# A change to a kernel

A Trainium2 kernel in Tile. Each change is traced through the code before it is run; then its result is given, and at the end why.

## The inputs

From the reference program:

~~~python
kernel_name = 'mk_cond_seq_d4_seqx_r4_7ec04a'
~~~

The reference program's inputs, by name, type and shape:

~~~text
x: float32 [4, 512, 256]
condB_gatescore: float32 [4]
itok_B_0_15: int32 [4]
itok_B_0_7: int32 [4]
itok_B_34_63: int32 [4]
fside_Bx16xSxS_0: float32 [4, 16, 512, 512]
mask_Bx1xSxS_bk0: bool [4, 1, 512, 512]
L0_cond_Wq: float32 [256, 256]
L0_cond_bq: float32 [256]
L0_cond_Wk: float32 [256, 256]
L0_cond_bk: float32 [256]
L0_cond_Wv: float32 [256, 256]
L0_cond_bv: float32 [256]
L0_cond_Wo: float32 [256, 256]
L0_cond_bo: float32 [256]
L0_cond_W1: float32 [256, 1024]
L0_cond_b1: float32 [1024]
L0_cond_W2: float32 [1024, 256]
L0_cond_b2: float32 [256]
L0_cond_gamma1: float32 [256]
L0_cond_beta1: float32 [256]
L0_cond_gamma2: float32 [256]
L0_cond_beta2: float32 [256]
L1_cond_down_W: float32 [64, 256]
L1_cond_down_b: float32 [64]
L1_cond_up_W: float32 [256, 64]
L1_cond_up_b: float32 [256]
L1_cond_expert_W: float32 [16, 64, 64]
L1_cond_expert_b: float32 [16, 64]
L1_cond_domain_emb: float32 [16, 64]
L1_cond_ln_gamma: float32 [256]
L1_cond_ln_beta: float32 [256]
L2_cond_Wi: float32 [8, 256, 1024]
L2_cond_bi: float32 [8, 1024]
L2_cond_Wo: float32 [8, 1024, 256]
L2_cond_bo: float32 [8, 256]
L2_cond_gamma: float32 [8, 256]
L2_cond_beta: float32 [8, 256]
L3_cond_W_ada: float32 [256, 512]
L3_cond_b_ada: float32 [512]
L3_cond_Wq: float32 [256, 256]
L3_cond_bq: float32 [256]
L3_cond_Wk: float32 [256, 256]
L3_cond_bk: float32 [256]
L3_cond_Wv: float32 [256, 256]
L3_cond_bv: float32 [256]
L3_cond_Wo: float32 [256, 256]
L3_cond_bo: float32 [256]
L3_cond_W1: float32 [256, 1024]
L3_cond_b1: float32 [1024]
L3_cond_W2: float32 [1024, 256]
L3_cond_b2: float32 [256]
L3_cond_g2: float32 [256]
L3_cond_beta2: float32 [256]
~~~

## The kernel

This version passes the check below.

~~~python
import math
from contextlib import ExitStack
import numpy as np
import concourse.bass as bass
import concourse.tile as tile
from concourse import mybir
from concourse.masks import make_identity
from concourse._compat import with_exitstack
F32 = mybir.dt.float32
F32R = mybir.dt.float32r
BF16 = mybir.dt.bfloat16
I32 = mybir.dt.int32
U8 = mybir.dt.uint8
AF = mybir.ActivationFunctionType
ALU = mybir.AluOpType
AX = mybir.AxisListType
B, T, D, H, DH, FF = 4, 512, 256, 16, 16, 1024
P = 128
NT = T // P
KT = D // P
FC = FF // P
A = 64
NEG = -1.0e30
LOOK, LAG = 3, 2
MARKS = []
@with_exitstack
def kernel_body(ctx, tc, I, out):
    nc = tc.nc
    sb = ctx.enter_context(tc.tile_pool(name="sb", bufs=1))
    psp = ctx.enter_context(tc.tile_pool(name="psp", bufs=1, space=bass.MemoryType.PSUM))
    drp = ctx.enter_context(tc.tile_pool(name="drp", bufs=1, space=bass.MemoryType.DRAM))
    cnt = [0]
    MARKS.clear()
    def mark(l):
        MARKS.append((nc.get_next_instruction_name(), l))
    def uid(s):
        cnt[0] += 1
        return f"{s}_{cnt[0]}"
    def st(shape, dt, tag, bufs=1):
        return sb.tile(shape, dt, tag=tag, name=uid(tag), bufs=bufs)
    def pt(shape, tag, bufs):
        return psp.tile(shape, F32, tag=tag, name=uid(tag), bufs=bufs)
    def mm_bank():
        return pt([P, 512], "mm", 2)
    ident = st([P, P], F32, "ident")
    make_identity(nc, ident)
    negid = st([P, P], BF16, "negid")
    nc.scalar.mul(negid, ident, NEG)
    one1 = st([1, 1], F32, "one1")
    nc.gpsimd.memset(one1, 1.0)
    mhalf = st([P, NT], F32, "mhalf")
    nc.gpsimd.memset(mhalf, -0.5)
    cmask = st([P, T], BF16, "cmask")
    nc.gpsimd.memset(cmask, 0.0)
    nc.gpsimd.affine_select(
        cmask[:, T - P :], cmask[:, T - P :], [[-1, P]], ALU.is_ge, NEG, base=0, channel_multiplier=1
    )
    def col_load(src, n, tag):
        t = st([P, n], F32, tag)
        nc.sync.dma_start(t, src.rearrange("(n p) -> p n", p=P))
        return t
    def row_bcast(src, n, tag, bufs=1):
        t = st([P, n], F32, tag, bufs)
        nc.sync.dma_start(t, src.partition_broadcast(P))
        return t
    def split(hi, lo, src):
        nc.vector.tensor_copy(hi, src)
        nc.vector.tensor_tensor(lo, src, hi.bitcast(F32), ALU.subtract)
    def dh(ap):
        return ap.rearrange("p (h d) -> p d h", d=DH)
    def mm3(o, l, r, start, stop):
        nc.tensor.matmul(o, l[0], r[0], start=start, stop=False)
        nc.tensor.matmul(o, l[0], r[1], start=False, stop=False)
        nc.tensor.matmul(o, l[1], r[0], start=False, stop=stop)
    def sl(pair, *idx):
        return tuple(t[idx] for t in pair)
    def load_w(src, k, n, tag, gamma=None, scale=None, hook=None, perm=False):
        raw = st([P, 1024], F32, "wst", 2)
        rv = raw[:, : k * n].rearrange("p (k n) -> p k n", n=n)
        nc.sync.dma_start(rv, src)
        if hook is not None:
            hook(rv)
        if gamma is not None:
            for kk in range(k):
                nc.vector.tensor_scalar(
                    rv[:, kk], rv[:, kk], gamma[:, kk : kk + 1], 1.0 if scale is None else scale, ALU.mult, ALU.mult
                )
        elif scale is not None:
            nc.vector.tensor_scalar(rv, rv, scale, None, ALU.mult)
        hi = st([P, k, n], F32R, tag + "h")
        lo = st([P, k, n], F32R, tag + "l")
        if perm:
            for kk in range(k):
                split(*(t[:, kk].rearrange("p (d h) -> p d h", d=DH) for t in (hi, lo)), dh(rv[:, kk]))
        else:
            split(hi, lo, rv)
        return hi, lo
    def fold_cols(rv, beta, bias_row, tag, scale, perm):
        br = st([1, 2, D], F32, "rowt", 1)
        nc.sync.dma_start(br[:, 0], bias_row.rearrange("(o n) -> o n", o=1))
        r = br[:, 1]
        rp = r.rearrange("p (d h) -> p d h", d=DH) if perm else r
        bp = dh(br[:, 0]) if perm else br[:, 0]
        if beta is not None:
            ps = mm_bank()
            for kk in range(KT):
                nc.tensor.matmul(ps[:1, :D], beta[:, kk : kk + 1], rv[:, kk], start=kk == 0, stop=kk == KT - 1)
            nc.vector.tensor_tensor(rp, dh(ps[:1, :D]) if perm else ps[:1, :D], bp, ALU.add)
        else:
            nc.vector.tensor_copy(rp, bp)
        ps = mm_bank()
        for f in range(KT):
            nc.tensor.matmul(ps[:, f : f + 1], r[:, f * P : (f + 1) * P], one1, start=True, stop=True)
        o = st([P, KT], F32, tag)
        nc.vector.tensor_scalar(o, ps[:, :KT], scale, None, ALU.mult)
        return o
    def fold_row(rv, k, beta, bias_b, tag):
        ps = mm_bank()
        for kk in range(k):
            nc.tensor.matmul(
                ps[:, :D], beta[:, kk : kk + 1].to_broadcast([P, P]), rv[:, kk, :], start=kk == 0, stop=kk == k - 1
            )
        o = st([P, D], F32, tag)
        nc.vector.tensor_tensor(o, ps[:, :D], bias_b, ALU.add)
        return o
    def ln_stats(x, eps):
        s6 = st([P, NT, 6], F32, "s6", 2)
        mv = st([P, NT, 2], F32, "mv", 3)
        for i in range(NT):
            nc.vector.bn_stats(s6[:, i], x[:, i])
            nc.vector.bn_aggr(mv[:, i], s6[:, i])
        ve = st([P, NT], F32, "ve", 2)
        nc.vector.tensor_scalar(ve, mv[:, :, 1], eps, None, ALU.add)
        rs = st([P, NT], F32, "rs", 3)
        nc.gpsimd.tensor_tensor(rs, ve, mhalf, ALU.pow)
        return mv, rs
    def ln_plain(x, eps):
        mv, rs = ln_stats(x, eps)
        h = st([P, NT, D], F32, "act", 2)
        for i in range(NT):
            nc.gpsimd.tensor_scalar(h[:, i], x[:, i], mv[:, i, 0:1], rs[:, i : i + 1], ALU.subtract, ALU.mult)
        return h
    def ln_affine(h, x, eps, gam, bet):
        mv, rs = ln_stats(x, eps)
        for i in range(NT):
            nc.vector.scalar_tensor_tensor(h[:, i], x[:, i], mv[:, i, 0:1], gam, ALU.subtract, ALU.mult)
            nc.vector.scalar_tensor_tensor(h[:, i], h[:, i], rs[:, i : i + 1], bet, ALU.mult, ALU.add)
    def trans_split(h):
        hi = st([P, KT, T], F32R, "hTh", 2)
        lo = st([P, KT, T], F32R, "hTl", 2)
        for k in range(KT):
            ps = mm_bank()
            for i in range(NT):
                nc.tensor.transpose(ps[:, i * P : (i + 1) * P], h[:, i, k * P : (k + 1) * P], ident)
            nc.scalar.copy(hi[:, k], ps)
            nc.vector.tensor_tensor(lo[:, k], ps, hi[:, k].bitcast(F32), ALU.subtract)
        return hi, lo
    vaug = []
    for j in range(2):
        v = st([P, NT, 18, 17], F32, f"vaug{j}")
        nc.gpsimd.memset(v, 0.0)
        nc.gpsimd.memset(v[:, :, 0:16, 16:17], 1.0)
        vaug.append(v)
    vcount = [0]
    def qkv(hT, W):
        scr = []
        for n, (w, bcol) in enumerate(((W["q"], W["bq"]), (W["k"], W["bk"]))):
            s = drp.tile([3, D, T], BF16, tag=f"scr{n}", name=uid("scr"), bufs=2)
            for f in range(KT):
                ps = mm_bank()
                for k in range(KT):
                    mm3(ps, sl(w, slice(None), k, slice(f * P, (f + 1) * P)), sl(hT, slice(None), k), k == 0, k == KT - 1)
                hml = st([P, 3, T], BF16, "qk", 1)
                r1 = st([P, T], F32, "g", 2)
                nc.scalar.activation(hml[:, 0], ps, AF.Identity, bias=bcol[:, f : f + 1])
                nc.vector.scalar_tensor_tensor(r1, ps, bcol[:, f : f + 1], hml[:, 0], ALU.add, ALU.subtract)
                nc.gpsimd.tensor_scalar(hml[:, 1], r1, 1.0, None, ALU.mult)
                nc.vector.tensor_tensor(hml[:, 2], r1, hml[:, 1], ALU.subtract)
                nc.sync.dma_start(s[:, f * P : (f + 1) * P, :].rearrange("c p t -> p c t"), hml)
            scr.append(s)
        va = vaug[vcount[0] % 2]
        vcount[0] += 1
        for i in range(NT):
            ps = mm_bank()
            for k in range(KT):
                mm3(ps[:, :D], sl(hT, slice(None), k, slice(i * P, (i + 1) * P)), sl(W["v"], slice(None), k), k == 0, k == KT - 1)
            nc.scalar.copy(va[:, i, 0:16, 0:16], ps[:, :D].rearrange("p (h d) -> p h d", d=DH))
        return scr[0], scr[1], va
    def attention(qkva, W, causal, bias=None, mask=None):
        qs, ks, va = qkva
        vflat = va.rearrange("p i h e -> p i (h e)")
        ctxt = st([P, NT, D], F32, "ctx", 1)
        stacks, avs_, scs, PTs, pss = {}, {}, {}, {}, {}
        def load_stack(f):
            qst = st([96, 8, T], BF16, "qst", 1)
            kst = st([96, 8, T], BF16, "kst", 1)
            qv, kv = (z.rearrange("c (d h) t -> (c d) h t", h=H)[:, 8 * f : 8 * f + 8] for z in (qs, ks))
            for r0, c in ((0, 0), (16, 0), (32, 0), (48, 1), (64, 1), (80, 2)):
                nc.sync.dma_start(qst[r0 : r0 + 16], qv[16 * c : 16 * c + 16])
            for r0, n in ((0, 48), (48, 32), (80, 16)):
                nc.sync.dma_start(kst[r0 : r0 + n], kv[:n])
            stacks[f] = (qst, kst)
        def nk_of(i):
            return i + 1 if causal else NT
        def first(t):
            g, i, hh = t
            if (g % 2, i, hh) == (0, 0, 0):
                load_stack(g // 2)
            if hh % 2 == 0:
                sc2 = st([P, 2, T], F32, "stage", 5)
                if bias is not None:
                    h0 = 4 * g + hh
                    nc.sync.dma_start(sc2, bias[h0 : h0 + 2, i * P : (i + 1) * P, :].rearrange("h q k -> q h k"))
                scs[t] = sc2[:, 0]
                scs[(g, i, hh + 1)] = sc2[:, 1]
            sc = scs[t]
            qst, kst = stacks[g // 2]
            h8 = 4 * (g % 2) + hh
            w = nk_of(i) * P
            ps = pt([P, 512], "s", 2)
            if mask is not None:
                nc.tensor.matmul(ps, negid, mask[:, i], start=True, stop=False)
            nc.tensor.matmul(
                ps[:, :w], qst[:, h8, i * P : (i + 1) * P], kst[:, h8, :w], start=mask is None, stop=True
            )
            add = cmask[:, T - w :] if causal else sc
            mx = st([P, 1], F32, "mx", 5)
            nc.vector.tensor_tensor_reduce(sc[:, :w], ps[:, :w], add, -1.0, 3.0e38, ALU.add, ALU.min, accum_out=mx)
            nc.gpsimd.tensor_scalar(sc[:, :w], sc[:, :w], -1.0, mx, ALU.mult, ALU.add)
        def second(t):
            g, i, hh = t
            sc = scs.pop(t)
            nk = nk_of(i)
            PT = st([P, NT, P], F32, "PT", 6)
            PTs[t] = PT
            pp = pt([P, 512], "pt", 2)
            for c in range(nk):
                nc.tensor.transpose(pp[:, c * P : (c + 1) * P], sc[:, c * P : (c + 1) * P], ident)
            nc.scalar.activation(PT[:, :nk].rearrange("p c q -> p (c q)"), pp[:, : nk * P], AF.Exp)
        def third(g, i):
            if i == 0:
                avs_[g] = pt([P, 512], "av", 1)
            av = avs_[g]
            nk = nk_of(i)
            for c in range(nk):
                for hh in range(4):
                    h = 4 * g + hh
                    nc.tensor.matmul(
                        av[32 * hh : 32 * hh + 32, i * P : (i + 1) * P],
                        vflat[:, c, 17 * h : 17 * h + 32],
                        PTs[(g, i, hh)][:, c],
                        start=c == 0, stop=c == nk - 1, tile_position=(0, 32 * hh),
                    )
            if i < NT - 1:
                return
            avs = st([P, T], F32, "avs", 1)
            nc.scalar.copy(avs, av)
            ps = pt([P, 512], "pt", 2)
            for i in range(NT):
                nc.tensor.transpose(ps[:, i * P : (i + 1) * P], avs[:, i * P : (i + 1) * P], ident)
            pv = ps.rearrange("p (i h e) -> p i h e", i=NT, h=4)
            rc = st([P, NT, 4, 1], F32, "rc", 2)
            nc.vector.reciprocal(rc, pv[:, :, :, 16:17])
            for i in range(NT):
                nc.vector.tensor_tensor(
                    ctxt[:, i, 64 * g : 64 * g + 64].rearrange("p (h d) -> p h d", d=DH),
                    pv[:, i, :, 0:16],
                    rc[:, i].to_broadcast([P, 4, DH]),
                    ALU.mult,
                )
        todo = [(g, i, hh) for g in range(4) for i in range(NT) for hh in range(4)]
        for n in range(len(todo) + LOOK + LAG):
            if n < len(todo):
                first(todo[n])
            if 0 <= n - LOOK < len(todo):
                second(todo[n - LOOK])
            m = n - LOOK - LAG
            if 0 <= m < len(todo) and m % 4 == 3:
                third(*todo[m][:2])
        return ctxt
    def proj_tok(lT, w, i, k_list):
        ps = mm_bank()
        n = len(k_list)
        for x, k in enumerate(k_list):
            mm3(ps[:, :D], sl(lT, slice(None), k, slice(i * P, (i + 1) * P)), sl(w, slice(None), k), x == 0, x == n - 1)
        return ps[:, :D]
    def ffn(hT, w1, w2, b1, kind, finish):
        pend = []
        def second(half, cc, gh, gl):
            if cc == 0:
                accs[half] = pt([P, 2, D], "acc", 1)
            acc = accs[half]
            for u in range(2):
                c = 2 * cc + u
                wh, wl = w2[c // 4][0][:, c % 4], w2[c // 4][1][:, c % 4]
                for i in range(2):
                    o = acc[:, i]
                    ts_ = slice(i * P, (i + 1) * P)
                    beg, end = c == 0 and i == 0, c == FC - 1
                    nc.tensor.matmul(o, gh[:, u, ts_], wh, start=beg, stop=False, skip_group_check=True)
                    nc.tensor.matmul(o, gh[:, u, ts_], wl, start=False, stop=False, skip_group_check=True)
                    nc.tensor.matmul(o, gl[:, u, ts_], wh, start=False, stop=end, skip_group_check=True)
            if cc == FC // 2 - 1:
                for i in range(2):
                    finish(2 * half + i, acc[:, i])
        accs = {}
        for half in range(2):
            tk = slice(half * 256, half * 256 + 256)
            for cc in range(FC // 2):
                ps = mm_bank().rearrange("p (u t) -> p u t", u=2)
                for u in range(2):
                    c = 2 * cc + u
                    cs = slice((c % 4) * P, (c % 4 + 1) * P)
                    for k in range(KT):
                        mm3(ps[:, u], sl(w1[c // 4], slice(None), k, cs), sl(hT, slice(None), k, tk), k == 0, k == KT - 1)
                g = st([P, 2, 256], F32, "g", 2)
                gh = st([P, 2, 256], F32R, "gh", 2)
                gl = st([P, 2, 256], F32R, "gl", 2)
                if kind == "gelu":
                    for u in range(2):
                        nc.scalar.activation(g[:, u], ps[:, u], AF.Gelu, bias=b1[:, 2 * cc + u : 2 * cc + u + 1])
                else:
                    z = st([P, 2, 256], F32, "z", 1)
                    for u in range(2):
                        c = 2 * cc + u
                        nc.scalar.activation(g[:, u], ps[:, u], AF.Tanh, bias=b1[1][:, c : c + 1], scale=0.851)
                        nc.scalar.activation(z[:, u], ps[:, u], AF.Identity, bias=b1[0][:, c : c + 1])
                    nc.gpsimd.tensor_scalar(g, g, 1.0, 1.0, ALU.mult, ALU.add)
                    nc.vector.tensor_tensor(g, z, g, ALU.mult)
                nc.scalar.copy(gh, g)
                nc.vector.tensor_tensor(gl, g, gh.bitcast(F32), ALU.subtract)
                pend.append((half, cc, gh, gl))
                if len(pend) > 1:
                    second(*pend.pop(0))
        second(*pend.pop(0))
    w2d = lambda a, k: a.rearrange("(k p) n -> p k n", p=P)
    W0 = {}
    def prep_attn(pre, Wd, gamma, beta):
        mark("prep")
        bo = row_bcast(I[f"{pre}_bo"], D, "z")
        r = {}
        for c, sc in (("q", 0.25), ("k", None), ("v", None)):
            def hook(rv):
                r["b"] = fold_cols(rv, beta, I[f"{pre}_b{c}"], f"A_fb{c}", sc or 1.0, c != "v")
            Wd[c] = load_w(w2d(I[f"{pre}_W{c}"], KT), KT, D, f"A_W{c}", gamma, sc, hook, c != "v")
            Wd["b" + c] = r["b"]
        bvf = r["b"]
        def hooko(rv):
            r["o"] = fold_row(rv, KT, bvf, bo, "A_fbo")
        Wd["o"] = load_w(w2d(I[f"{pre}_Wo"], KT), KT, D, "A_Wo", None, None, hooko)
        Wd["bo"] = r["o"]
    def load_ffn(src1, src2, gamma, hook=None, scale2=None):
        w1, w2 = [], []
        for n in range(2):
            raw = st([P, 1024], F32, "wst", 2)
            rv = raw.rearrange("p (k n) -> p k n", n=FF // 2)
            nc.sync.dma_start(rv, src1[:, :, n * 512 : n * 512 + 512])
            if hook is not None:
                hook(rv, n)
            if gamma is not None:
                for k in range(KT):
                    nc.vector.tensor_scalar(rv[:, k], rv[:, k], gamma[:, k : k + 1], None, ALU.mult)
            w1.append((st([P, KT, FF // 2], F32R, "F1h", 3), st([P, KT, FF // 2], F32R, "F1l", 3)))
            split(*w1[-1], rv)
            raw = st([P, 1024], F32, "wst", 2)
            r2 = raw.rearrange("p (k n) -> p k n", n=D)
            nc.sync.dma_start(r2, src2[:, 4 * n : 4 * n + 4])
            if scale2 is not None:
                nc.vector.tensor_scalar(r2, r2, scale2, None, ALU.mult)
            w2.append((st([P, FC // 2, D], F32R, "F2h", 2), st([P, FC // 2, D], F32R, "F2l", 2)))
            split(*w2[-1], r2)
        return w1, w2
    def prep_ffn(pre, Wd, gamma, beta, sig):
        mark("prep")
        b1 = col_load(I[f"{pre}_b1"], FC, "F_b1")
        def hook(rv, n):
            ps = mm_bank()
            for f in range(4):
                for kk in range(KT):
                    nc.tensor.matmul(
                        ps[:, f : f + 1], rv[:, kk, f * P : (f + 1) * P], beta[:, kk : kk + 1],
                        start=kk == 0, stop=kk == KT - 1,
                    )
            nc.vector.tensor_tensor(b1[:, 4 * n : 4 * n + 4], ps[:, :4], b1[:, 4 * n : 4 * n + 4], ALU.add)
        Wd["w1"], Wd["w2"] = load_ffn(
            w2d(I[f"{pre}_W1"], KT), w2d(I[f"{pre}_W2"], FC), gamma, hook, 0.5 if sig else None
        )
        if sig:
            b17 = st([P, FC], F32, "F_b17")
            nc.vector.tensor_scalar(b17, b1, 0.851, None, ALU.mult)
            Wd["b1"] = (b1, b17)
        else:
            Wd["b1"] = b1
        Wd["b2"] = row_bcast(I[f"{pre}_b2"], D, "F_b2")
    X, XA, Q, C = {}, {}, {}, {}
    gate = row_bcast(I["condB_gatescore"], B, "gate")
    def l0_pre(b):
        mark(f"l0pre.{b}")
        x = st([P, NT, D], F32, "X", 4)
        nc.sync.dma_start(x, I["x"][b].rearrange("(i p) d -> p i d", p=P))
        h = ln_plain(x, 1e-5)
        hT = trans_split(h)
        X[b] = x
        Q[b] = qkv(hT, W0)
    def l0_att(b):
        mark(f"l0att.{b}")
        C[b] = attention(Q[b], W0, True)
    def l0_post(b):
        mark(f"wo.{b}")
        x, c = X[b], C[b]
        cT = trans_split(c)
        x1 = st([P, NT, D], F32, "act", 2)
        for i in range(NT):
            ps = proj_tok(cT, W0["o"], i, range(KT))
            nc.vector.tensor_tensor(x1[:, i], ps, W0["bo"], ALU.add)
            nc.gpsimd.tensor_tensor(x1[:, i], x[:, i], x1[:, i], ALU.add)
        XA[b] = x1
    def l0_ffn(b):
        mark(f"l0_ffn.{b}")
        x, x1 = X[b], XA[b]
        hT = trans_split(ln_plain(x1, 1e-5))
        for i in range(NT):
            nc.gpsimd.tensor_tensor(x1[:, i], x1[:, i], x[:, i], ALU.subtract)
            nc.gpsimd.tensor_tensor(x1[:, i], x1[:, i], W0["b2"], ALU.add)
        def finish(i, acc):
            nc.vector.tensor_tensor(x1[:, i], acc, x1[:, i], ALU.add)
            nc.vector.scalar_tensor_tensor(x[:, i], x1[:, i], gate[:, b : b + 1], x[:, i], ALU.mult, ALU.add)
        ffn(hT, W0["w1"], W0["w2"], W0["b1"], "gelu", finish)
    W1 = {}
    def prep_l1():
        mark("prep")
        raw = st([P, 1024], F32, "wst", 2)
        dw = raw[:A, :D]
        nc.sync.dma_start(dw, I["L1_cond_down_W"])
        ps = mm_bank()
        for k in range(KT):
            nc.tensor.transpose(ps[:, k * A : (k + 1) * A], dw[:, k * P : (k + 1) * P], ident[:A, :A])
        dwt = st([P, KT, A], F32, "g", 2)
        nc.scalar.copy(dwt, ps[:, : KT * A].rearrange("p (k a) -> p k a", a=A))
        W1["down"] = (st([P, KT, A], F32R, "dwh"), st([P, KT, A], F32R, "dwl"))
        split(*W1["down"], dwt)
        raw = st([P, 1024], F32, "wst", 2)
        uw = raw[:, : KT * A].rearrange("p (k a) -> p k a", a=A)
        nc.sync.dma_start(uw, I["L1_cond_up_W"].rearrange("(k p) a -> p k a", p=P))
        ps = mm_bank()
        for k in range(KT):
            nc.tensor.transpose(ps[:A, k * P : (k + 1) * P], uw[:, k], ident)
        uwt = st([A, D], F32, "g", 2)
        nc.scalar.copy(uwt, ps[:A, :D])
        W1["up"] = (st([A, D], F32R, "uwh"), st([A, D], F32R, "uwl"))
        split(*W1["up"], uwt)
        db = st([A, 1], F32, "db")
        nc.sync.dma_start(db, I["L1_cond_down_b"].rearrange("(a o) -> a o", o=1))
        W1["db"] = db
        W1["ub"] = row_bcast(I["L1_cond_up_b"], D, "ub")
        W1["g"] = row_bcast(I["L1_cond_ln_gamma"], D, "l1g")
        W1["be"] = row_bcast(I["L1_cond_ln_beta"], D, "l1b")
        ids = st([A, B], I32, "ids")
        nc.sync.dma_start(ids, I["itok_B_0_15"].partition_broadcast(A))
        idf = st([A, B], F32, "idf")
        nc.vector.tensor_copy(idf, ids)
        ge = st([A, B], F32, "ge")
        nc.vector.tensor_scalar(ge, idf, 0.0, None, ALU.is_ge)
        val = st([A, B], F32, "val")
        nc.vector.tensor_scalar(val, idf, 15.0, None, ALU.is_le)
        nc.vector.tensor_tensor(val, val, ge, ALU.mult)
        inv = st([A, B], F32, "inv")
        nc.vector.tensor_scalar(inv, val, -1.0, 1.0, ALU.mult, ALU.add)
        idc = st([1, B], I32, "idc")
        nc.vector.tensor_scalar(idc, ids[0:1], 0, 15, ALU.max, ALU.min)
        W1["ex"] = []
        for b in range(B):
            rv = nc.sync.value_load(idc[0:1, b : b + 1], min_val=0, max_val=15)
            ew = st([A, A], F32, "ew", 1)
            nc.sync.dma_start(ew, I["L1_cond_expert_W"][bass.ds(rv, 1)].rearrange("e o a -> (e o) a"))
            eb = st([A, 2], F32, "eb", 1)
            nc.sync.dma_start(eb[:, 0:1], I["L1_cond_expert_b"][bass.ds(rv, 1)].rearrange("e a -> a e"))
            nc.sync.dma_start(eb[:, 1:2], I["L1_cond_domain_emb"][bass.ds(rv, 1)].rearrange("e a -> a e"))
            ps = mm_bank()
            nc.tensor.transpose(ps[:A, :A], ew, ident[:A, :A])
            we = st([A, A], F32, "we", 1)
            nc.vector.tensor_scalar(we, ident[:A, :A], inv[:, b : b + 1], None, ALU.mult)
            nc.vector.scalar_tensor_tensor(we, ps[:A, :A], val[:, b : b + 1], we, ALU.mult, ALU.add)
            pair = (st([A, A], F32R, f"weh{b}"), st([A, A], F32R, f"wel{b}"))
            split(*pair, we)
            bb = st([A, 1], F32, f"ebb{b}")
            nc.vector.scalar_tensor_tensor(bb, eb[:, 0:1], val[:, b : b + 1], eb[:, 1:2], ALU.mult, ALU.add)
            W1["ex"].append((pair, bb))
    def l1(b):
        mark(f"l1.{b}")
        x = X[b]
        xT = trans_split(x)
        ps = mm_bank()
        for k in range(KT):
            mm3(ps[:A], sl(W1["down"], slice(None), k), sl(xT, slice(None), k), k == 0, k == KT - 1)
        g = st([P, T], F32, "g", 2)
        nc.scalar.activation(g[:A], ps[:A], AF.Gelu, bias=W1["db"])
        gh = st([P, T], F32R, "gh", 2)
        gl = st([P, T], F32R, "gl", 2)
        split(gh[:A], gl[:A], g[:A])
        pair, bb = W1["ex"][b]
        ps = mm_bank()
        mm3(ps[:A], pair, (gh[:A], gl[:A]), True, True)
        gh2 = st([P, T], F32R, "gh", 2)
        gl2 = st([P, T], F32R, "gl", 2)
        nc.scalar.activation(gh2[:A], ps[:A], AF.Identity, bias=bb)
        nc.vector.scalar_tensor_tensor(gl2[:A], ps[:A], bb, gh2[:A].bitcast(F32), ALU.add, ALU.subtract)
        xr = st([P, NT, D], F32, "act", 2)
        for i in range(NT):
            nc.gpsimd.tensor_tensor(xr[:, i], x[:, i], W1["ub"], ALU.add)
            ps = mm_bank()
            ts_ = slice(i * P, (i + 1) * P)
            mm3(ps[:, :D], (gh2[:A, ts_], gl2[:A, ts_]), W1["up"], True, True)
            nc.vector.tensor_tensor(xr[:, i], ps[:, :D], xr[:, i], ALU.add)
        ln_affine(x, xr, 1e-5, W1["g"], W1["be"])
    W2 = {}
    def prep_l2_idx():
        ids = st([1, B], I32, "ids2")
        nc.sync.dma_start(ids, I["itok_B_0_7"].rearrange("(o b) -> o b", o=1))
        nc.vector.tensor_scalar(ids, ids, 0, 7, ALU.max, ALU.min)
        W2["ids"] = ids
    def l2(b):
        mark(f"l2.{b}")
        x = X[b]
        rv = nc.sync.value_load(W2["ids"][0:1, b : b + 1], min_val=0, max_val=7)
        dsl = bass.ds(rv, 1)
        w1, w2 = load_ffn(
            I["L2_cond_Wi"][dsl].rearrange("e (k p) n -> p (e k) n", p=P),
            I["L2_cond_Wo"][dsl].rearrange("e (k p) n -> p (e k) n", p=P),
            None,
        )
        b1 = st([P, FC], F32, "E_b1", 2)
        nc.sync.dma_start(b1, I["L2_cond_bi"][dsl].rearrange("e (n p) -> p (e n)", p=P))
        rows = st([P, 3, D], F32, "E_rows", 1)
        for n, nm in enumerate(("bo", "gamma", "beta")):
            nc.sync.dma_start(rows[:, n], I[f"L2_cond_{nm}"][dsl].rearrange("e d -> (e d)").partition_broadcast(P))
        xT = trans_split(x)
        xr = st([P, NT, D], F32, "act", 2)
        for i in range(NT):
            nc.gpsimd.tensor_tensor(xr[:, i], x[:, i], rows[:, 0], ALU.add)
        def finish(i, acc):
            nc.vector.tensor_tensor(xr[:, i], acc, xr[:, i], ALU.add)
        ffn(xT, w1, w2, b1, "gelu", finish)
        ln_affine(x, xr, 1e-12, rows[:, 1], rows[:, 2])
    W3 = {}
    half = D // 2
    freqs = np.exp(np.arange(half, dtype=np.float32) * np.float32(-math.log(10000.0) / (half - 1))).astype(np.float32)
    def prep_ada():
        mark("prep")
        fr = st([P, 1], F32, "fr")
        io = st([P, 1], F32, "io")
        nc.sync.dma_start(fr, I["freqs"].rearrange("(p o) -> p o", o=1))
        ids = st([P, B], I32, "ids3")
        nc.sync.dma_start(ids, I["itok_B_34_63"].partition_broadcast(P))
        tf = st([P, B], F32, "tf")
        nc.vector.tensor_copy(tf, ids)
        q0 = st([P, B], F32, "q0")
        qh = st([P, B], BF16, "q0h")
        ql = st([P, B], F32, "q0l")
        nc.vector.tensor_scalar(q0, tf, 0.01, None, ALU.mult)
        nc.vector.tensor_copy(qh, q0)
        nc.vector.tensor_tensor(ql, q0, qh, ALU.subtract)
        nc.vector.scalar_tensor_tensor(tf, qh, -100.0, tf, ALU.mult, ALU.add)
        nc.vector.scalar_tensor_tensor(tf, ql, -100.0, tf, ALU.mult, ALU.add)
        nc.vector.scalar_tensor_tensor(tf, tf, 0.01, q0, ALU.mult, ALU.add)
        nc.vector.tensor_scalar(tf, tf, 4000.0, None, ALU.mult)
        e = st([P, B], F32, "e3")
        nc.vector.tensor_scalar(e, tf, fr, None, ALU.mult)
        s = st([P, 2, B], F32, "s3")
        ni = st([P, B], I32, "ni")
        nf = st([P, B], F32, "nf")
        y = st([P, B], F32, "y3")
        C1 = 6.28125
        C2 = float(np.float32(2 * math.pi - C1))
        C3 = float(2 * math.pi - C1 - float(np.float32(2 * math.pi - C1)))
        for n in range(2):
            nc.vector.tensor_scalar(y, e, 1.0 / (2 * math.pi), 0.25 * n, ALU.mult, ALU.add)
            nc.vector.tensor_copy(ni, y)
            nc.vector.tensor_copy(nf, ni)
            nc.vector.scalar_tensor_tensor(y, nf, -C1, e, ALU.mult, ALU.add)
            nc.vector.scalar_tensor_tensor(y, nf, -C2, y, ALU.mult, ALU.add)
            nc.vector.scalar_tensor_tensor(y, nf, -C3, y, ALU.mult, ALU.add)
            if n:
                nc.vector.tensor_scalar(y, y, math.pi / 2, None, ALU.add)
            nc.vector.tensor_scalar(nf, y, math.pi, -2 * math.pi, ALU.is_gt, ALU.mult)
            nc.vector.tensor_tensor(y, y, nf, ALU.add)
            nc.vector.tensor_scalar(nf, y, -math.pi, 2 * math.pi, ALU.is_lt, ALU.mult)
            nc.vector.tensor_tensor(y, y, nf, ALU.add)
            nc.vector.tensor_scalar(y, y, 3.14159, -3.14159, ALU.min, ALU.max)
            nc.scalar.activation(s[:, n], y, AF.Sin)
        th = st([P, 2, B], F32, "th3")
        nc.scalar.activation(th, s, AF.Tanh, scale=0.5)
        nc.vector.tensor_scalar(th, th, 0.5, 0.5, ALU.mult, ALU.add)
        nc.vector.tensor_tensor(s, s, th, ALU.mult)
        W3["emb"] = s
    def ada(b):
        raw = st([P, 1024], F32, "wst", 2)
        wa = raw[:, : KT * 2 * D].rearrange("p (k n) -> p k n", n=2 * D)
        nc.sync.dma_start(wa, w2d(I["L3_cond_W_ada"], KT))
        bb = st([P, 2 * D], F32, "g", 2)
        nc.sync.dma_start(bb, I["L3_cond_b_ada"].partition_broadcast(P))
        ps = mm_bank()
        for k in range(KT):
            nc.tensor.matmul(ps, W3["emb"][:, k, b : b + 1].to_broadcast([P, P]), wa[:, k], start=k == 0, stop=k == KT - 1)
        ss = st([P, 2, D], F32, "z", 1)
        nc.vector.tensor_tensor(ss.rearrange("p n d -> p (n d)"), ps, bb, ALU.add)
        nc.vector.tensor_scalar(ss[:, 0], ss[:, 0], 1.0, None, ALU.add)
        return ss
    def l3_pre(b):
        mark(f"l3pre.{b}")
        ss = ada(b)
        x = X[b]
        ln_affine(x, x, 1e-5, ss[:, 0], ss[:, 1])
        hT = trans_split(x)
        Q[b] = qkv(hT, W3)
    def l3_att(b):
        mark(f"l3att.{b}")
        m8 = st([P, NT, T // 4], I32, "qk", 1)
        nc.sync.dma_start(m8, I["mask_Bx1xSxS_bk0"][b, 0].rearrange("(i p) k -> p i k", p=P))
        mk = st([P, NT, T], BF16, "mk", 1)
        nc.vector.tensor_copy(mk.rearrange("p i k -> p (i k)"), m8.rearrange("p i k -> p (i k)").bitcast(U8))
        C[b] = attention(Q[b], W3, False, I["fside_Bx16xSxS_0"][b], mk)
    def l3_post(b):
        mark(f"wo.{b}")
        x, c = X[b], C[b]
        cT = trans_split(c)
        for i in range(NT):
            nc.gpsimd.tensor_tensor(x[:, i], x[:, i], W3["bo"], ALU.add)
            ps = proj_tok(cT, W3["o"], i, range(KT))
            nc.vector.tensor_tensor(x[:, i], ps, x[:, i], ALU.add)
    def l3_ffn(b):
        mark(f"l3_ffn.{b}")
        x = X[b]
        hT = trans_split(ln_plain(x, 1e-5))
        for i in range(NT):
            nc.gpsimd.tensor_tensor(x[:, i], x[:, i], W3["b2"], ALU.add)
        def finish(i, acc):
            nc.vector.tensor_tensor(x[:, i], acc, x[:, i], ALU.add)
            nc.sync.dma_start(out[b, i * P : (i + 1) * P, :], x[:, i])
        ffn(hT, W3["w1"], W3["w2"], W3["b1"], "sig", finish)
    cols = {k: col_load(I[k], KT, k) for k in (
        "L0_cond_gamma1", "L0_cond_beta1", "L0_cond_gamma2", "L0_cond_beta2", "L3_cond_g2", "L3_cond_beta2")}
    prep_attn("L0_cond", W0, cols["L0_cond_gamma1"], cols["L0_cond_beta1"])
    l0_pre(0)
    l0_att(0)
    l0_pre(1)
    prep_ffn("L0_cond", W0, cols["L0_cond_gamma2"], cols["L0_cond_beta2"], False)
    prep_ada()
    prep_l1()
    prep_l2_idx()
    l0_att(1)
    l0_post(0)
    l0_ffn(0)
    l0_pre(2)
    l0_att(2)
    l0_post(1)
    l0_ffn(1)
    l0_pre(3)
    l0_att(3)
    l0_post(2)
    l0_ffn(2)
    l0_post(3)
    prep_attn("L3_cond", W3, None, None)
    l0_ffn(3)
    l1(0)
    l2(0)
    l3_pre(0)
    for b in range(B):
        l3_att(b)
        if b < B - 1:
            l1(b + 1)
            l2(b + 1)
            l3_pre(b + 1)
        else:
            prep_ffn("L3_cond", W3, cols["L3_cond_g2"], cols["L3_cond_beta2"], True)
        l3_post(b)
    for b in range(B):
        l3_ffn(b)
_INS = [
    "x", "condB_gatescore", "itok_B_0_15", "itok_B_0_7", "itok_B_34_63", "fside_Bx16xSxS_0", "mask_Bx1xSxS_bk0",
    *[f"L0_cond_{n}" for n in ("Wq", "bq", "Wk", "bk", "Wv", "bv", "Wo", "bo", "W1", "b1", "W2", "b2",
                               "gamma1", "beta1", "gamma2", "beta2")],
    *[f"L1_cond_{n}" for n in ("down_W", "down_b", "up_W", "up_b", "expert_W", "expert_b", "domain_emb",
                               "ln_gamma", "ln_beta")],
    *[f"L2_cond_{n}" for n in ("Wi", "bi", "Wo", "bo", "gamma", "beta")],
    *[f"L3_cond_{n}" for n in ("W_ada", "b_ada", "Wq", "bq", "Wk", "bk", "Wv", "bv", "Wo", "bo", "W1", "b1",
                               "W2", "b2", "g2", "beta2")],
]
def kernel(**inputs):
    import concourse.bacc as bacc
    from concourse.bass_utils import run_bass_kernel_spmd
    nc = bacc.Bacc("TRN2", target_bir_lowering=False, num_devices=1)
    half = D // 2
    arrays = {n: np.ascontiguousarray(inputs[n]) for n in _INS}
    arrays["mask_Bx1xSxS_bk0"] = arrays["mask_Bx1xSxS_bk0"].view(np.int32)
    arrays["freqs"] = np.exp(
        np.arange(half, dtype=np.float32) * np.float32(-math.log(10000.0) / (half - 1))
    ).astype(np.float32)
    I = {}
    feed = {}
    for n, a in arrays.items():
        feed[f"in_{n}_dram"] = a
        I[n] = nc.dram_tensor(f"in_{n}_dram", a.shape, mybir.dt.from_np(a.dtype), kind="ExternalInput").ap()
    out = nc.dram_tensor("out_0_dram", (B, T, D), F32, kind="ExternalOutput").ap()
    with tile.TileContext(nc) as tc:
        kernel_body(tc, I, out)
    r = run_bass_kernel_spmd(nc, [feed], core_ids=[0])
    return r.results[0]["out_0_dram"]
~~~

## The check

Each version is built for the chip and then run in the instruction-level simulator with its race detector on. The run must end, and the outputs must be finite and agree with the reference within bounds. A version can fail by a data race, a semaphore race, a deadlock, NaN or inf, wrong values, a read of memory that it has not written, or a refusal by the build. The simulator fills memory that was never written with NaN and refuses most reads of bytes that still belong to an earlier tile. Tile gives a tile its slot at its first write; tiles of one tag take their slots in the order in which the code first writes them, while other ready work may be reordered; a deadlock over slots is found when the kernel is built.

## Change 1, to the kernel above

~~~diff
--- before.py
+++ after.py
@@ -22,6 +22,7 @@
 A = 64
 NEG = -1.0e30
 LOOK, LAG = 3, 2
+AHEAD = 0
 MARKS = []
 @with_exitstack
 def kernel_body(ctx, tc, I, out):
@@ -96,7 +97,7 @@
             split(hi, lo, rv)
         return hi, lo
     def fold_cols(rv, beta, bias_row, tag, scale, perm):
-        br = st([1, 2, D], F32, "rowt", 1)
+        br = st([1, 2, D], F32, "g", 2)
         nc.sync.dma_start(br[:, 0], bias_row.rearrange("(o n) -> o n", o=1))
         r = br[:, 1]
         rp = r.rearrange("p (d h) -> p d h", d=DH) if perm else r
@@ -123,6 +124,14 @@
         o = st([P, D], F32, tag)
         nc.vector.tensor_tensor(o, ps[:, :D], bias_b, ALU.add)
         return o
+    def spill(b):
+        xs = drp.tile([T, D], F32, tag="xs", name=uid("xs"), bufs=4)
+        nc.sync.dma_start(xs.rearrange("(i p) d -> p i d", p=P), X[b])
+        X[b] = xs
+    def fetch(b):
+        x = st([P, NT, D], F32, "X", 3)
+        nc.sync.dma_start(x, X[b].rearrange("(i p) d -> p i d", p=P))
+        X[b] = x
     def ln_stats(x, eps):
         s6 = st([P, NT, 6], F32, "s6", 2)
         mv = st([P, NT, 2], F32, "mv", 3)
@@ -170,7 +179,7 @@
                 ps = mm_bank()
                 for k in range(KT):
                     mm3(ps, sl(w, slice(None), k, slice(f * P, (f + 1) * P)), sl(hT, slice(None), k), k == 0, k == KT - 1)
-                hml = st([P, 3, T], BF16, "qk", 1)
+                hml = st([P, 3, T], BF16, "qk", 2)
                 r1 = st([P, T], F32, "g", 2)
                 nc.scalar.activation(hml[:, 0], ps, AF.Identity, bias=bcol[:, f : f + 1])
                 nc.vector.scalar_tensor_tensor(r1, ps, bcol[:, f : f + 1], hml[:, 0], ALU.add, ALU.subtract)
@@ -186,88 +195,162 @@
                 mm3(ps[:, :D], sl(hT, slice(None), k, slice(i * P, (i + 1) * P)), sl(W["v"], slice(None), k), k == 0, k == KT - 1)
             nc.scalar.copy(va[:, i, 0:16, 0:16], ps[:, :D].rearrange("p (h d) -> p h d", d=DH))
         return scr[0], scr[1], va
-    def attention(qkva, W, causal, bias=None, mask=None):
+    kstk = []
+    for j in range(2):
+        k_ = st([99, 4, T], BF16, f"kst{j}")
+        nc.gpsimd.memset(k_[96:99], 1.0)
+        kstk.append(k_)
+    kcount = [0]
+    def load_stack(qs, ks, g):
+        qst = st([99, 4, T], BF16, "qst", 2)
+        kst = kstk[kcount[0] % 2]
+        kcount[0] += 1
+        qv, kv = (z.rearrange("c (d h) t -> (c d) h t", h=H)[:, 4 * g : 4 * g + 4] for z in (qs, ks))
+        for r0, c in ((0, 0), (16, 0), (32, 0), (48, 1), (64, 1), (80, 2)):
+            nc.sync.dma_start(qst[r0 : r0 + 16], qv[16 * c : 16 * c + 16])
+        for r0, n in ((0, 48), (48, 32), (80, 16)):
+            nc.sync.dma_start(kst[r0 : r0 + n], kv[:n])
+        return qst, kst
+    def normalise(av, g, ctxt):
+        avs = st([P, T], F32, "avs", 1)
+        nc.scalar.copy(avs, av)
+        ps = pt([P, 512], "pt", 2)
+        for i in range(NT):
+            nc.tensor.transpose(ps[:, i * P : (i + 1) * P], avs[:, i * P : (i + 1) * P], ident)
+        pv = ps.rearrange("p (i h e) -> p i h e", i=NT, h=4)
+        rc = st([P, NT, 4, 1], F32, "rc", 2)
+        nc.vector.reciprocal(rc, pv[:, :, :, 16:17])
+        for i in range(NT):
+            nc.vector.tensor_tensor(
+                ctxt[:, i, 64 * g : 64 * g + 64].rearrange("p (h d) -> p h d", d=DH),
+                pv[:, i, :, 0:16],
+                rc[:, i].to_broadcast([P, 4, DH]),
+                ALU.mult,
+            )
+    def causal_attention(qkva):
         qs, ks, va = qkva
         vflat = va.rearrange("p i h e -> p i (h e)")
         ctxt = st([P, NT, D], F32, "ctx", 1)
-        stacks, avs_, scs, PTs, pss = {}, {}, {}, {}, {}
-        def load_stack(f):
-            qst = st([96, 8, T], BF16, "qst", 1)
-            kst = st([96, 8, T], BF16, "kst", 1)
-            qv, kv = (z.rearrange("c (d h) t -> (c d) h t", h=H)[:, 8 * f : 8 * f + 8] for z in (qs, ks))
-            for r0, c in ((0, 0), (16, 0), (32, 0), (48, 1), (64, 1), (80, 2)):
-                nc.sync.dma_start(qst[r0 : r0 + 16], qv[16 * c : 16 * c + 16])
-            for r0, n in ((0, 48), (48, 32), (80, 16)):
-                nc.sync.dma_start(kst[r0 : r0 + n], kv[:n])
-            stacks[f] = (qst, kst)
-        def nk_of(i):
-            return i + 1 if causal else NT
+        stk, mxs, PTs, av = {}, {}, {}, {}
+        def peak(g, n):
+            i, hh = n // 4, n % 4
+            if n == 0:
+                stk[g] = load_stack(qs, ks, g)
+                mxs[g] = st([P, NT, 4], F32, "mx4", 2)
+            qst, kst = stk[g]
+            w = (i + 1) * P
+            ps = pt([P, 512], "s", 2)
+            nc.tensor.matmul(ps[:, :w], qst[:96, hh, i * P : w], kst[:96, hh, :w], start=True, stop=True)
+            nc.vector.tensor_tensor_reduce(
+                ps[:, :w], ps[:, :w], cmask[:, T - w :], -1.0, 3.0e38, ALU.add, ALU.min,
+                accum_out=mxs[g][:, i, hh : hh + 1],
+            )
+            if n == 15:
+                mx = mxs.pop(g)
+                b16 = st([P, 2, NT, 4], BF16, "mb", 2)
+                m3 = st([P, NT, 3, 4], F32, "m3", 2)
+                r = st([P, NT, 4], F32, "mr", 2)
+                nc.vector.tensor_copy(b16[:, 0], mx)
+                nc.vector.tensor_copy(m3[:, :, 0], b16[:, 0])
+                nc.vector.tensor_tensor(r, mx, b16[:, 0], ALU.subtract)
+                nc.vector.tensor_copy(b16[:, 1], r)
+                nc.vector.tensor_copy(m3[:, :, 1], b16[:, 1])
+                nc.vector.tensor_tensor(m3[:, :, 2], r, b16[:, 1], ALU.subtract)
+                ps = pt([P, 512], "s", 2)
+                for j in range(NT):
+                    nc.tensor.transpose(
+                        ps[:12, j * P : (j + 1) * P], m3[:, j].rearrange("p y h -> p (y h)"), ident
+                    )
+                mr = st([12, T], BF16, "mrow", 1)
+                nc.scalar.copy(mr, ps[:12])
+                sc = drp.tile([12, T], BF16, tag="mscr", name=uid("mscr"), bufs=2)
+                nc.sync.dma_start(sc, mr)
+                nc.sync.dma_start(qst[96:99], sc.rearrange("(y h) t -> y h t", y=3))
+        def weigh(g, n):
+            c, hh = n // 4, n % 4
+            qst, kst = stk[g]
+            w = T - c * P
+            if hh % 2 == 0:
+                PTs[(g, c, hh // 2)] = st([P, 2, T], F32, "PT", 3)
+            PT = PTs[(g, c, hh // 2)]
+            ps = pt([P, 512], "pt", 2)
+            nc.tensor.matmul(ps[:, :w], kst[:, hh, c * P : (c + 1) * P], qst[:, hh, c * P :], start=True, stop=True)
+            nc.scalar.activation(PT[:, hh % 2, :w], ps[:, :w], AF.Exp)
+            if hh % 2 == 1:
+                nc.gpsimd.affine_select(
+                    PT[:, :, :P], PT[:, :, :P], [[0, 2], [1, P]], ALU.is_ge, 0.0, base=0, channel_multiplier=-1
+                )
+        def gather(g, c):
+            if c == 0:
+                av[g] = pt([P, 512], "av", 1)
+            for hh in range(4):
+                h = 4 * g + hh
+                nc.tensor.matmul(
+                    av[g][32 * hh : 32 * hh + 32, c * P :],
+                    vflat[:, c, 17 * h : 17 * h + 32],
+                    PTs[(g, c, hh // 2)][:, hh % 2, : T - c * P],
+                    start=c == 0, stop=c == NT - 1, tile_position=(0, 32 * hh), skip_group_check=True,
+                )
+            if c == NT - 1:
+                normalise(av[g], g, ctxt)
+        for n in range(16 * 5 + AHEAD + 2):
+            if n < 64:
+                peak(n // 16, n % 16)
+            m = n - 16 - AHEAD
+            if 0 <= m < 64:
+                weigh(m // 16, m % 16)
+            m -= 2
+            if 0 <= m < 64 and m % 4 == 3:
+                gather(m // 16, m % 16 // 4)
+        return ctxt
+    def attention(qkva, bias, mask):
+        qs, ks, va = qkva
+        vflat = va.rearrange("p i h e -> p i (h e)")
+        ctxt = st([P, NT, D], F32, "ctx", 1)
+        stk, avs_, scs, PTs = {}, {}, {}, {}
         def first(t):
             g, i, hh = t
-            if (g % 2, i, hh) == (0, 0, 0):
-                load_stack(g // 2)
+            if (i, hh) == (0, 0):
+                stk[g] = load_stack(qs, ks, g)
             if hh % 2 == 0:
                 sc2 = st([P, 2, T], F32, "stage", 5)
-                if bias is not None:
-                    h0 = 4 * g + hh
-                    nc.sync.dma_start(sc2, bias[h0 : h0 + 2, i * P : (i + 1) * P, :].rearrange("h q k -> q h k"))
+                h0 = 4 * g + hh
+                nc.sync.dma_start(sc2, bias[h0 : h0 + 2, i * P : (i + 1) * P, :].rearrange("h q k -> q h k"))
                 scs[t] = sc2[:, 0]
                 scs[(g, i, hh + 1)] = sc2[:, 1]
             sc = scs[t]
-            qst, kst = stacks[g // 2]
-            h8 = 4 * (g % 2) + hh
-            w = nk_of(i) * P
+            qst, kst = stk[g]
             ps = pt([P, 512], "s", 2)
-            if mask is not None:
-                nc.tensor.matmul(ps, negid, mask[:, i], start=True, stop=False)
-            nc.tensor.matmul(
-                ps[:, :w], qst[:, h8, i * P : (i + 1) * P], kst[:, h8, :w], start=mask is None, stop=True
-            )
-            add = cmask[:, T - w :] if causal else sc
+            nc.tensor.matmul(ps, negid, mask[:, i], start=True, stop=False)
+            nc.tensor.matmul(ps, qst[:96, hh, i * P : (i + 1) * P], kst[:96, hh], start=False, stop=True)
             mx = st([P, 1], F32, "mx", 5)
-            nc.vector.tensor_tensor_reduce(sc[:, :w], ps[:, :w], add, -1.0, 3.0e38, ALU.add, ALU.min, accum_out=mx)
-            nc.gpsimd.tensor_scalar(sc[:, :w], sc[:, :w], -1.0, mx, ALU.mult, ALU.add)
+            nc.vector.tensor_tensor_reduce(sc, ps, sc, -1.0, 3.0e38, ALU.add, ALU.min, accum_out=mx)
+            nc.gpsimd.tensor_scalar(sc, sc, -1.0, mx, ALU.mult, ALU.add)
         def second(t):
             g, i, hh = t
             sc = scs.pop(t)
-            nk = nk_of(i)
-            PT = st([P, NT, P], F32, "PT", 6)
-            PTs[t] = PT
+            if hh % 2 == 0:
+                PTs[(g, i, hh // 2)] = st([P, 2, T], F32, "PT", 3)
+            PT = PTs[(g, i, hh // 2)]
             pp = pt([P, 512], "pt", 2)
-            for c in range(nk):
+            for c in range(NT):
                 nc.tensor.transpose(pp[:, c * P : (c + 1) * P], sc[:, c * P : (c + 1) * P], ident)
-            nc.scalar.activation(PT[:, :nk].rearrange("p c q -> p (c q)"), pp[:, : nk * P], AF.Exp)
+            nc.scalar.activation(PT[:, hh % 2], pp, AF.Exp)
         def third(g, i):
             if i == 0:
                 avs_[g] = pt([P, 512], "av", 1)
             av = avs_[g]
-            nk = nk_of(i)
-            for c in range(nk):
+            for c in range(NT):
                 for hh in range(4):
                     h = 4 * g + hh
                     nc.tensor.matmul(
                         av[32 * hh : 32 * hh + 32, i * P : (i + 1) * P],
                         vflat[:, c, 17 * h : 17 * h + 32],
-                        PTs[(g, i, hh)][:, c],
-                        start=c == 0, stop=c == nk - 1, tile_position=(0, 32 * hh),
+                        PTs[(g, i, hh // 2)][:, hh % 2, c * P : (c + 1) * P],
+                        start=c == 0, stop=c == NT - 1, tile_position=(0, 32 * hh),
                     )
-            if i < NT - 1:
-                return
-            avs = st([P, T], F32, "avs", 1)
-            nc.scalar.copy(avs, av)
-            ps = pt([P, 512], "pt", 2)
-            for i in range(NT):
-                nc.tensor.transpose(ps[:, i * P : (i + 1) * P], avs[:, i * P : (i + 1) * P], ident)
-            pv = ps.rearrange("p (i h e) -> p i h e", i=NT, h=4)
-            rc = st([P, NT, 4, 1], F32, "rc", 2)
-            nc.vector.reciprocal(rc, pv[:, :, :, 16:17])
-            for i in range(NT):
-                nc.vector.tensor_tensor(
-                    ctxt[:, i, 64 * g : 64 * g + 64].rearrange("p (h d) -> p h d", d=DH),
-                    pv[:, i, :, 0:16],
-                    rc[:, i].to_broadcast([P, 4, DH]),
-                    ALU.mult,
-                )
+            if i == NT - 1:
+                normalise(av, g, ctxt)
         todo = [(g, i, hh) for g in range(4) for i in range(NT) for hh in range(4)]
         for n in range(len(todo) + LOOK + LAG):
             if n < len(todo):
@@ -396,18 +479,20 @@
     gate = row_bcast(I["condB_gatescore"], B, "gate")
     def l0_pre(b):
         mark(f"l0pre.{b}")
-        x = st([P, NT, D], F32, "X", 4)
+        x = st([P, NT, D], F32, "act", 2)
         nc.sync.dma_start(x, I["x"][b].rearrange("(i p) d -> p i d", p=P))
         h = ln_plain(x, 1e-5)
         hT = trans_split(h)
-        X[b] = x
         Q[b] = qkv(hT, W0)
     def l0_att(b):
         mark(f"l0att.{b}")
-        C[b] = attention(Q[b], W0, True)
+        C[b] = causal_attention(Q[b])
     def l0_post(b):
         mark(f"wo.{b}")
-        x, c = X[b], C[b]
+        c = C[b]
+        x = st([P, NT, D], F32, "X", 3)
+        nc.sync.dma_start(x, I["x"][b].rearrange("(i p) d -> p i d", p=P))
+        X[b] = x
         cT = trans_split(c)
         x1 = st([P, NT, D], F32, "act", 2)
         for i in range(NT):
@@ -426,6 +511,7 @@
             nc.vector.tensor_tensor(x1[:, i], acc, x1[:, i], ALU.add)
             nc.vector.scalar_tensor_tensor(x[:, i], x1[:, i], gate[:, b : b + 1], x[:, i], ALU.mult, ALU.add)
         ffn(hT, W0["w1"], W0["w2"], W0["b1"], "gelu", finish)
+        spill(b)
     W1 = {}
     def prep_l1():
         mark("prep")
@@ -488,6 +574,7 @@
             W1["ex"].append((pair, bb))
     def l1(b):
         mark(f"l1.{b}")
+        fetch(b)
         x = X[b]
         xT = trans_split(x)
         ps = mm_bank()
@@ -615,11 +702,11 @@
         Q[b] = qkv(hT, W3)
     def l3_att(b):
         mark(f"l3att.{b}")
-        m8 = st([P, NT, T // 4], I32, "qk", 1)
+        m8 = st([P, NT, T // 4], I32, "qk", 2)
         nc.sync.dma_start(m8, I["mask_Bx1xSxS_bk0"][b, 0].rearrange("(i p) k -> p i k", p=P))
         mk = st([P, NT, T], BF16, "mk", 1)
         nc.vector.tensor_copy(mk.rearrange("p i k -> p (i k)"), m8.rearrange("p i k -> p (i k)").bitcast(U8))
-        C[b] = attention(Q[b], W3, False, I["fside_Bx16xSxS_0"][b], mk)
+        C[b] = attention(Q[b], I["fside_Bx16xSxS_0"][b], mk)
     def l3_post(b):
         mark(f"wo.{b}")
         x, c = X[b], C[b]
@@ -628,8 +715,10 @@
             nc.gpsimd.tensor_tensor(x[:, i], x[:, i], W3["bo"], ALU.add)
             ps = proj_tok(cT, W3["o"], i, range(KT))
             nc.vector.tensor_tensor(x[:, i], ps, x[:, i], ALU.add)
+        spill(b)
     def l3_ffn(b):
         mark(f"l3_ffn.{b}")
+        fetch(b)
         x = X[b]
         hT = trans_split(ln_plain(x, 1e-5))
         for i in range(NT):
~~~

### Trace

1. Hunks in order.
- `AHEAD = 0`.
- `fold_cols`: `br` moves from tag `rowt` to `g` (2 slots, 2048 B).
- New `spill`/`fetch`: DRAM tag `xs`, bufs=4; SBUF tag `X`, 3 slots.
- `qk` goes from 1 slot to 2.
- Persistent `kst0/1` [99,4,T]; `qst` [99,4,T] with 2 slots; per-g `load_stack`; `normalise` factored out.
- New `causal_attention` (`peak`, `weigh`, `gather`), with tags `mx4`, `mb`, `m3`, `mr`, `mrow`, `mscr`, and PSUM `s`, `pt`, `av`.
- `attention` specialised to the masked form; `PT` becomes [P,2,T] with 3 slots.
- `l0_pre` puts x in `act`; `l0_post` reloads x; spills end `l0_ffn` and `l3_post`; fetches begin `l1` and `l3_ffn`.

2. Space. Stacks before: 8192 + 8192. Now: 2×4096 + 2×4096, equal. `PT`: 6×2048 = 3×4096, equal. `qk` +3072, `X` −4096, `rowt` −2048, `mrow` +1024, small tiles: `mx4` 128, `mb` 128, `m3` 384, `mr` 128. The net is −1280 B before padding of the small tiles. PSUM stays at mm 2, s 2, pt 2, av 1, acc 1 = 8 banks. Space closes.

3. `br` in `g`. The tile is [1,2,256] fp32 = 2048 B, the size of the largest other `g` tiles. Its last reader is the matmul with `one1`. No second `g` tile is needed inside `fold_cols`, so a third is never demanded while two are held. Closed.

4. Who writes the stacks? `k_[96:99]` is set to 1.0 once, and the loads fill rows 0..47, 48..79, 80..95 of `kst`. `qst` rows 0..95 come from six loads; rows 96..98 come from the `mscr` read. Are rows 96..98 of `qst` read before that? `peak` reads `qst[:96]`, and `attention` reads `qst[:96]` and `kst[:96]`. Only `weigh` reads all 99, and group g starts it after `peak(g,15)` is traced. The dependency on the DMA into `qst[96:99]` is tracked. Closed.

5. `peak` arithmetic. Trip i=0: w=128, `qst[:96, hh, 0:128]` against `kst[:96, hh, :128]`, `cmask[:, 384:]`. Trip i=3: w=512, `cmask[:, 0:]`, whose last 128 columns are the triangle. The reduce negates and takes the min, so `mx` is −max; the old following line `sc * -1 + mx` agrees with this sign. The output is now PSUM. Is that legal? It is fp32 with one PSUM tensor input, and the Trainium skill's PSUM page allows 4-byte VectorE writes and one PSUM tensor input. Only `accum_out` is used afterwards. Masked entries are 1e30, finite, and lose the min.

6. Carrying −max. `b16[:,0]` = bf16(mx), `r` = mx − that, `b16[:,1]` = bf16(r), and `m3[:,:,2]` = the remainder. `m3[:, j]` is [P,3,4], flattened y-major to 12. Each transpose gives `ps[:12, j*P:(j+1)*P]`; four of them fill 512 columns before `nc.scalar.copy(mr, ps[:12])`. `(y h) t -> y h t` with y=3 gives [3,4,512], matching `qst[96:99]`. Head hh and token t line up with `qst[:, hh, t]`. Rows of ones in `kst` times the three parts sum to −max at about 24 bits. Every piece of `m3` and both halves of `b16` are written before they are read.

7. `weigh` for c=0: w=512; `kst[:, hh, 0:128]` is [99,128] and `qst[:, hh, 0:]` is [99,512], giving score[k,q] − max[q] in one bank. For c=3: w=128, columns 384..511. K=99 from partition 0 for both operands. The triangle: pattern `[[0,2],[1,P]]` with multiplier −1 gives q − k ≥ 0, kept; otherwise 0. Rows k and first-block columns q share the same base c*P, so it is the right diagonal. Both halves of `PT` have been written when hh is odd, and w ≥ 128 covers `:P`.

8. Could Exp overflow above the diagonal? There k>q is not part of the max, so the exponent may be positive. Infinity needs a difference above about 88. Queries are scaled by 0.25 and come from a normalised input; the input draw is not printed. The fill is a select, so even a large value is replaced rather than multiplied by zero. This stays a small open risk.

9. `gather`. c=0 writes `av[32hh:32hh+32, 0:512]` with start; c=1 adds to columns 128..511, c=2 to 256.., c=3 to 384... Does a start wipe a neighbour? The skill's PSUM page says first_mm clears bits per bank × 32-partition quadrant, and each hh owns one quadrant. All 512 columns have their bits set at c=0, so the later ones add. Queries in block j receive keys c ≤ j: causal and complete. The stop at c=3 names only columns 384..511; the same page says last_mm has no observable effect, and the call passes `skip_group_check=True`. The largest slice of V is 17·15+32 = 287 ≤ 306.

10. Slots of `PT`. Pairs are created at m=0, 2, 4. At m=5, m−2=3 fires `gather(0,0)` and frees two; the fourth tile comes at m=6. Three slots suffice. The loop has 82 trips; the last, n=81, gives m−2=63, which is `gather(3,3)`. `weigh(3,15)` was at n=79. In `attention`, LOOK=3 and LAG=2 give the same pattern: `second` creates its fourth pair at index 6 and `third` fires when `second` is at index 5.

11. Stack reuse. Group 2 loads at n=32; `weigh(0,15)` was at n=31. So both `qst` slot 0 and `kst0` have had all their group-0 readers traced. In the persistent `kst`, writes after reads are ordered by tracking. Group 1 loads at n=16 into the other pair. With AHEAD=0 no third group is alive. `mx4` likewise has at most two alive.

12. `ctx` has one slot, and `l0_att(1)` is traced before `l0_post(0)`. Is there a cycle? ctx(1) waits for the transposes of ctx(0) in `l0_post(0)`. Those need `mm`, `hTh`, `hTl`, none used by `causal_attention`. The new `X` load there has a free slot and waits on nothing in attention. The blocked side holds only `pt`, `av`, `avs`, `rc`. Other ready work may go ahead, so there is no cycle.

13. `act`, 2 slots. `l0_pre` uses x and h; x ends with `ln_plain`, h with `trans_split`. Around `l0_pre(2)`, x takes the slot of h from `l0_ffn(0)`, and h takes that of x1(0) after `finish`. x1(3) is alive with h in `l0_ffn(3)`: two. Closed.

14. `X` and `xs`. X(2) is spilled before `l0_post(3)` loads X(3). Later X(b) and X(b+1) are alive until `l3_post(b)` spills: two of three. The fifth `xs` tile comes in `l3_post(0)`; xs(0) is read by `fetch(0)` in `l1(0)`, which is earlier. Writes through `finish` precede `spill(b)` in trace order, and the DRAM write-then-read is a tracked tile. `l0_pre` no longer sets `X[b]`; the first reader, `l0_ffn`, follows `l0_post`, which sets it.

15. `attention` by name: `normalise(av, g, ctxt)` gets `av = avs_[g]`, and its loop variable is local. `PTs[(g, i, hh // 2)][:, hh % 2, c*P:...]` matches the Exp output laid out by chunk. The mask matmul starts the bank and the score matmul adds. Closed.

16. Weighing: no step ends in a fault. The riskiest new access is `weigh` reading `qst[96:99]`, closed by `nc.sync.dma_start(qst[96:99], ...)` at n == 15. Next are the partial stop on `av`, closed by `skip_group_check=True` and by last_mm having no observable effect, and the unmasked Exp, which depends on the size of the scores. The forecast is a pass.

Verdict before the run: it passes the check (chance of passing: 81 in 100).

### Result

The version passed the check.

## Why change 1 passed

A near version was refused by the build:

~~~text
ValueError: Not enough space for pool "sb" with 211.59375 kb per partition, max_allocated=0 in MemoryType.SB. There was 207.8740234375 kb per partition left
  Pool allocated at kernel.py:30
  line 782, in kernel: kernel_body(tc, I, out)
~~~

From that version to this one (the hunks that bear on the fault; 2 others are left out):

~~~diff
--- before.py
+++ after.py
@@ -23,5 +23,5 @@
 NEG = -1.0e30
 LOOK, LAG = 3, 2
-AHEAD = 4
+AHEAD = 0
 MARKS = []
 @with_exitstack
@@ -98,5 +98,5 @@
         return hi, lo
     def fold_cols(rv, beta, bias_row, tag, scale, perm):
-        br = st([1, 2, D], F32, "rowt", 1)
+        br = st([1, 2, D], F32, "g", 2)
         nc.sync.dma_start(br[:, 0], bias_row.rearrange("(o n) -> o n", o=1))
         r = br[:, 1]
@@ -125,4 +125,12 @@
         nc.vector.tensor_tensor(o, ps[:, :D], bias_b, ALU.add)
         return o
+    def spill(b):
+        xs = drp.tile([T, D], F32, tag="xs", name=uid("xs"), bufs=4)
+        nc.sync.dma_start(xs.rearrange("(i p) d -> p i d", p=P), X[b])
+        X[b] = xs
+    def fetch(b):
+        x = st([P, NT, D], F32, "X", 3)
+        nc.sync.dma_start(x, X[b].rearrange("(i p) d -> p i d", p=P))
+        X[b] = x
     def ln_stats(x, eps):
         s6 = st([P, NT, 6], F32, "s6", 2)
@@ -172,5 +180,5 @@
                 for k in range(KT):
                     mm3(ps, sl(w, slice(None), k, slice(f * P, (f + 1) * P)), sl(hT, slice(None), k), k == 0, k == KT - 1)
-                hml = st([P, 3, T], BF16, "qk", 1)
+                hml = st([P, 3, T], BF16, "qk", 2)
                 r1 = st([P, T], F32, "g", 2)
                 nc.scalar.activation(hml[:, 0], ps, AF.Identity, bias=bcol[:, f : f + 1])
@@ -234,7 +242,6 @@
             ps = pt([P, 512], "s", 2)
             nc.tensor.matmul(ps[:, :w], qst[:96, hh, i * P : w], kst[:96, hh, :w], start=True, stop=True)
-            junk = st([P, T], BF16, "junk", 1)
             nc.vector.tensor_tensor_reduce(
-                junk[:, :w], ps[:, :w], cmask[:, T - w :], -1.0, 3.0e38, ALU.add, ALU.min,
+                ps[:, :w], ps[:, :w], cmask[:, T - w :], -1.0, 3.0e38, ALU.add, ALU.min,
                 accum_out=mxs[g][:, i, hh : hh + 1],
             )
@@ -255,5 +262,5 @@
                         ps[:12, j * P : (j + 1) * P], m3[:, j].rearrange("p y h -> p (y h)"), ident
                     )
-                mr = st([12, T], BF16, "mrow", 2)
+                mr = st([12, T], BF16, "mrow", 1)
                 nc.scalar.copy(mr, ps[:12])
                 sc = drp.tile([12, T], BF16, tag="mscr", name=uid("mscr"), bufs=2)
@@ -473,9 +480,8 @@
     def l0_pre(b):
         mark(f"l0pre.{b}")
-        x = st([P, NT, D], F32, "X", 4)
+        x = st([P, NT, D], F32, "act", 2)
         nc.sync.dma_start(x, I["x"][b].rearrange("(i p) d -> p i d", p=P))
         h = ln_plain(x, 1e-5)
         hT = trans_split(h)
-        X[b] = x
         Q[b] = qkv(hT, W0)
     def l0_att(b):
@@ -484,5 +490,8 @@
     def l0_post(b):
         mark(f"wo.{b}")
-        x, c = X[b], C[b]
+        c = C[b]
+        x = st([P, NT, D], F32, "X", 3)
+        nc.sync.dma_start(x, I["x"][b].rearrange("(i p) d -> p i d", p=P))
+        X[b] = x
         cT = trans_split(c)
         x1 = st([P, NT, D], F32, "act", 2)
@@ -503,4 +512,5 @@
             nc.vector.scalar_tensor_tensor(x[:, i], x1[:, i], gate[:, b : b + 1], x[:, i], ALU.mult, ALU.add)
         ffn(hT, W0["w1"], W0["w2"], W0["b1"], "gelu", finish)
+        spill(b)
     W1 = {}
     def prep_l1():
@@ -705,6 +716,8 @@
             ps = proj_tok(cT, W3["o"], i, range(KT))
             nc.vector.tensor_tensor(x[:, i], ps, x[:, i], ALU.add)
+        spill(b)
     def l3_ffn(b):
         mark(f"l3_ffn.{b}")
+        fetch(b)
         x = X[b]
         hT = trans_split(ln_plain(x, 1e-5))
~~~

The change fits in SBUF, and that was its most exposed point. The near version's message gives 211.59375 kb wanted and 207.8740234375 kb left, so it was about 3.72 KiB over.

The lines that differ account for these bytes per partition:
- `rowt` becomes a `g` tile: −2048.
- `junk` gives way to a write back into `ps`: −1024.
- `mrow` goes from 2 slots to 1: −1024.
- `X` goes from 4 slots to 3: −4096.
- `qk` goes from 1 slot to 2: +3072.

The sum is −5120 B, which gives 206.59375 kb, about 1.28 KiB under the limit. The refusal rule is in the message; the sizes are in the code.

Three `X` slots suffice because `l0_pre` reads x through `act`, `l0_post` reloads it, and `spill(b)` ends `l0_ffn` and `l3_post`. At most two `X` tiles are then alive. `fetch` restores them from `xs`.

The stacks hold because `AHEAD = 0` puts `weigh(0,15)` at n=31, before group 2 loads at n=32. With the near version's `AHEAD = 4` it falls at n=35. By the code's order, the third `qst` tile would then want a slot that still has later readers, and `kst0` would be reloaded early. The space refusal came first, so this is not run.

On a chip. No chip run of this version is shown, and a pass in the simulator leaves that open.

The trace in hindsight. The forecast was right. Step 2 decided it: its −1280 B against the passing kernel recounts correctly (+3072 −4096 −2048 +1024 +768). Steps 11 and 14 close the slot risks.

Step 12 is false in "The blocked side holds only `pt`, `av`, `avs`, `rc`". `gather(0,3)` comes at n=33, when `qst` tiles of groups 1 and 2 and the first `PT` tile of group 1 have also been traced. `l0_post` uses none of those tags, so its conclusion stands.

Step 8 rested on the input draw, which is not printed. The run settles that no inf or NaN was reported for these inputs, not for larger scores. It also settles the partial stop in step 9, for the checker only.

To carry over. When a rewrite adds tiles or slots to a nearly full SBUF pool, sum every tag's slot bytes. When a slot is removed to pay for them, list the tiles of that tag alive at once, and recheck two-slot stacks against the look-ahead constant.
